# A change to a kernel

A Trainium2 kernel in raw Bass. Each change is traced through the code before it is run; then its result is given, and at the end why.

## The inputs

The reference program's inputs, by name, type and shape:

~~~text
x: float32 [2, 512, 128]
ctx_1024: float32 [2, 77, 128]
g_xattn: float32 [2]
g_ffn: float32 [2]
L0_xattn_w_sim: float32 [384]
L0_xattn_b_sim: float32 [1]
L0_xattn_W_qv: float32 [512, 128]
L0_xattn_b_qv: float32 [128]
L0_ffn_wg: float32 [128, 8]
L0_ffn_w1: float32 [8, 128, 512]
L0_ffn_b1: float32 [8, 512]
L0_ffn_w2: float32 [8, 512, 128]
L0_ffn_b2: float32 [8, 128]
L1_xattn_W_sq: float32 [128, 128]
L1_xattn_b_sq: float32 [128]
L1_xattn_W_sk: float32 [128, 128]
L1_xattn_b_sk: float32 [128]
L1_xattn_W_sv: float32 [128, 128]
L1_xattn_b_sv: float32 [128]
L1_xattn_W_so: float32 [128, 128]
L1_xattn_b_so: float32 [128]
L1_xattn_W_cq: float32 [128, 128]
L1_xattn_b_cq: float32 [128]
L1_xattn_W_ck: float32 [128, 128]
L1_xattn_b_ck: float32 [128]
L1_xattn_W_cv: float32 [128, 128]
L1_xattn_b_cv: float32 [128]
L1_xattn_W_co: float32 [128, 128]
L1_xattn_b_co: float32 [128]
L1_xattn_W_ff1: float32 [128, 512]
L1_xattn_b_ff1: float32 [512]
L1_xattn_W_ff2: float32 [512, 128]
L1_xattn_b_ff2: float32 [128]
L1_xattn_g_ln1: float32 [128]
L1_xattn_b_ln1: float32 [128]
L1_xattn_g_ln2: float32 [128]
L1_xattn_b_ln2: float32 [128]
L1_xattn_g_ln3: float32 [128]
L1_xattn_b_ln3: float32 [128]
L1_ffn_Wg: float32 [128, 24]
L1_ffn_W1: float32 [24, 128, 512]
L1_ffn_b1: float32 [24, 512]
L1_ffn_W2: float32 [24, 512, 128]
L1_ffn_b2: float32 [24, 128]
L1_ffn_ln_hid_w: float32 [4, 512]
L1_ffn_ln_hid_b: float32 [4, 512]
L1_ffn_ln_out_w: float32 [128]
L1_ffn_ln_out_b: float32 [128]
~~~

## The kernel

This version passes the check below. Parts that the changes do not touch are left out, as marked.

~~~python
from contextlib import ExitStack
import concourse.bass as bass
from concourse import mybir
F32 = mybir.dt.float32
BF16 = mybir.dt.bfloat16
U32 = mybir.dt.uint32
ALU = mybir.AluOpType
ACT = mybir.ActivationFunctionType
AX = mybir.AxisListType
P = 128
D = 128
B, SEQ = 2, 512
TB = SEQ // P
T = B * TB
N = B * SEQ
J = 77
NH, HD = 16, 8
HG = NH // 4
QK_SCALE = HD ** -0.5
E0, C0 = 8, 256
F0 = 512
E1, NG, C1 = 24, 4, 22
M1 = NG * C1
CG = E1 * C1
F1 = 512
KP = 96
BIG = 1e30
SKIP = 1e6
LN_EPS = 1e-5
MOE_EPS = 1e-6
V_BSQ, V_BSK, V_BCQ, V_BCK, V_BFF1, V_LN1, V_LN2, V_LN3, V_B1 = 0, 1, 2, 3, 4, 8, 10, 12, 14
NV = V_B1 + E0 * F0 // P
(R_QV, R_SV, R_SO, R_CV, R_CO, R_FF2, R_LNW, R_LNB) = range(8)
(W_SQ, W_SK, W_SV, W_SO, W_CQ, W_CK, W_CV, W_CO) = range(8)
MU = 4 * 8
LEAD = 44
class Chain:
    def __init__(self, eng, sem):
        self.eng, self.sem, self.n = eng, sem, 0
    def step(self, ins):
        ins.then_inc(self.sem, 1)
        self.n += 1
        return self.n
    def wait(self, n=None):
        self.eng.wait_ge(self.sem, self.n if n is None else n)
    def link(self, ins):
        self.step(ins)
        self.wait()
def flamingo_kernel(nc, a, out):
    ctx = ExitStack()
    with ctx:
        def sb(name, shape, dt=F32):
            return ctx.enter_context(nc.sbuf_tensor(name, shape, dt))
        def sem(name):
            return ctx.enter_context(nc.semaphore(name))
        def sems(name, n):
            return [sem(f"{name}{i}") for i in range(n)]
# ... lines 58 to 67 left out
        def r1(start, n, parts=P):
            return R1[0:parts, start:start + n]
# ... lines 70 to 84 left out
        Q9 = r1(0, 8192).bitcast(BF16).rearrange("p (h t) -> p h t", h=NH)
        K9 = r1(8192, 8192).bitcast(BF16).rearrange("p (h t) -> p h t", h=NH)
# ... lines 87 to 90 left out
        PT = [r1(8192 * b, 8192, J).rearrange("p (h t) -> p h t", h=NH) for b in range(B)]
        PC = 8 * J
# ... lines 93 to 101 left out
        ring = [R2[0:M1, 512 * i:512 * i + 512] for i in range(4)]
        R3 = sb("R3", [P, B * NH * J])
        kbd = R3[:, :].rearrange("p (b h j) -> p b h j", b=B, h=NH)
        slots1T = R3[:, 0:E1 * M1]
        hid1T = [R3[:, 4 * M1 * i:4 * M1 * (i + 1)].rearrange("p (f c) -> p f c", f=4) for i in range(4)]
        t1 = sb("t1", [P, T, D])
        t2 = sb("t2", [P, T, D])
        t3 = sb("t3", [P, T, D])
        xn = sb("xn", [P, T, D])
        xT = sb("xT", [P, N])
        attn = sb("attn", [P, T, D])
        attnT = sb("attnT", [P, N])
        flat = lambda tile: tile[:, :, :].rearrange("p t d -> p (t d)")
        x2, xres, xa = t1, t2, t3
        qf, kf = flat(attn), attnT[:, :]
        combT = attnT[0:E1, :]
        ident = sb("ident", [P, P])
        ones_f = sb("ones_f", [P, P])
        ones_b = sb("ones_b", [P, P], BF16)
        before = sb("before", [P, P], BF16)
        rev = sb("rev", [P, E1])
        group_row = sb("group_row", [P, T])
        head_of = sb("head_of", [P, NH])
        zeros = sb("zeros", [P, 528])
        wsim_row = sb("wsim_row", [3, P])
        wsim = sb("wsim", [P, 3])
        vrow = sb("vrow", [NV, P])
        vcol = sb("vcol", [P, NV])
        bias = sb("bias", [P, 8, D])
        gates = sb("gates", [P, 4])
        tg = sb("tg", [P, 6])
        bsim = sb("bsim", [1, 1])
        wx = sb("wx", [P, 8, D])
        wg0 = sb("wg0", [P, E0])
        wg1 = sb("wg1", [P, E1])
        ff1 = sb("ff1", [P, 512])
        ff2 = sb("ff2", [P, 4, D])
        cx = sb("cx", [J, B, D])
        cxT = sb("cxT", [P, B * J])
        imgT = sb("imgT", [P, B * J])
        rT = sb("rT", [P, B * J])
        simrow = sb("simrow", [1, B * J])
        kcT = sb("kcT", [P, B * J])
        vaug = sb("vaug", [P, T, NH, HD + 1])
        vcaug = sb("vcaug", [J, B, NH, HD + 1])
        st6 = sb("st6", [P, T, 6])
        mv = sb("mv", [P, T, 2])
        var_eps = sb("var_eps", [P, 2, T])
        std = sb("std", [P, 2, T])
# ... lines 151 to 158 left out
        mparts = R0[0:MU, 4096:4096 + HG * 3 * P // 2].bitcast(BF16).rearrange("p (g i c) -> p g i c", g=HG, i=3)
        rden = sb("rden", [P, NH])
        rdl = sb("rdl", [P, T * E1])
        rkey = sb("rkey", [P, T * E1])
# ... lines 163 to 171 left out
        ps = ctx.enter_context(nc.psum_tensor("ps", [P, 8, 512], F32))
        bank = lambda i: ps[:, i, :]
        disp0_d = nc.dram_tensor("disp0_d", (E0 * C0, D), F32).ap()
        y0_d = nc.dram_tensor("y0_d", (E0 * C0, D), F32).ap()
        qk_d = nc.dram_tensor("qk_d", (2, 3, P, N), BF16).ap()
        h1_d = nc.dram_tensor("h1_d", (E1 * M1, F1), F32).ap()
        disp2_d = nc.dram_tensor("disp2_d", (E1 * M1, F1), F32).ap()
        y1_d = nc.dram_tensor("y1_d", (E1 * M1, D), F32).ap()
        pool_self, dve_self, act_self = sem("pool_self"), sem("dve_self"), sem("act_self")
        consts = sem("consts")
        ld_x, ld_cx, ld_vec, ld_gate = sem("ld_x"), sem("ld_cx"), sem("ld_vec"), sem("ld_gate")
        ld_wqv, ld_bias, ld_wx, ld_w0 = sem("ld_wqv"), sem("ld_bias"), sem("ld_wx"), sem("ld_w0")
        ld_ff, ld_hid, ld_W1, ld_W2 = sem("ld_ff"), sem("ld_hid"), sem("ld_W1"), sem("ld_W2")
        zeroed = sem("zeroed")
        ln_stats, ln_std, ln_out, ln_tp, xT_ready = (
            sem("ln_stats"), sem("ln_std"), sem("ln_out"), sem("ln_tp"), sem("xT_ready"))
        tanh_ready, vcol_ready = sem("tanh_ready"), sem("vcol_ready")
        cx_tp, cxT_ready, rT_ready, simrow_mm, simrow_ready = (
            sem("cx_tp"), sem("cxT_ready"), sem("rT_ready"), sem("simrow_mm"), sem("simrow_ready"))
        sim_mm, simmax, sim_sub, sim_exp, sim_norm = (
            sem("sim_mm"), sem("simmax"), sem("sim_sub"), sem("sim_exp"), sem("sim_norm"))
        mrow_tp, mrow_max, mrow_mm, batt_sub, batt_exp, batt_mm = (
            sem("mrow_tp"), sem("mrow_max"), sem("mrow_mm"), sem("batt_sub"), sem("batt_exp"), sem("batt_mm"))
        simT_tp, simT_ready, hq_mm, hqT_ready, prodT_ready, w14_ready, hcq_mm, x1_ready = (
            sem("simT_tp"), sem("simT_ready"), sem("hq_mm"), sem("hqT_ready"), sem("prodT_ready"),
            sem("w14_ready"), sem("hcq_mm"), sem("x1_ready"))
        logits_mm, route_sub, route_exp, onehot, loc_mm, rows_ready = (
            sem("logits_mm"), sem("route_sub"), sem("route_exp"), sem("onehot"), sem("loc_mm"), sem("rows_ready"))
        kc_mm, kc_ready, kbd_ready, vc_ready = sem("kc_mm"), sem("kc_ready"), sem("kbd_ready"), sem("vc_ready")
        scattered, ld_slots = sem("scattered"), sems("ld_slots", 4)
        slots0_tp, slots0T_ready, h0_mm, h0_act, h0_dve, y0_mm, y0_row, y0_wr = (
            sem("slots0_tp"), sem("slots0T_ready"), sem("h0_mm"), sem("h0_act"), sem("h0_dve"),
            sem("y0_mm"), sem("y0_row"), sem("y0_wr"))
        gathered = sems("gathered", T)
        x2_ready = sem("x2_ready")
        qk_mm, v_mm, qk_ready, qk_parts, v_ready = (
            sem("qk_mm"), sem("v_mm"), sem("qk_ready"), sem("qk_parts"), sem("v_ready"))
        part_wr = sems("part_wr", 6)
        ld_qk, ld_max = sems("ld_qk", 2), sems("ld_max", HG)
        s1_mm, s1_max, max_tp, max_neg, max_parts = (
            sem("s1_mm"), sem("s1_max"), sem("max_tp"), sem("max_neg"), sem("max_parts"))
        s2_mm, s2_exp, pv_mm, oT_ready, o_tp, o_norm = (
            sem("s2_mm"), sem("s2_exp"), sem("pv_mm"), sem("oT_ready"), sem("o_tp"), sem("o_norm"))
        attn_tp, attnT_ready, proj_mm, xa_ready = sem("attn_tp"), sem("attnT_ready"), sem("proj_mm"), sem("xa_ready")
        qc_mm, qc_ready, c_mm, c_sub, c_exp, c_tp, c_PT, c_pv = (
            sem("qc_mm"), sem("qc_ready"), sem("c_mm"), sem("c_sub"), sem("c_exp"), sem("c_tp"), sem("c_PT"), sem("c_pv"))
        ff_mm, ff_gelu, ff2_mm, x4_ready = sem("ff_mm"), sem("ff_gelu"), sem("ff2_mm"), sem("x4_ready")
        y_parts, slot_onehot, disp_mm = sem("y_parts"), sem("slot_onehot"), sem("disp_mm")
        slots1T_ready, h1_mm, h1_act, h1_dve = (
            sem("slots1T_ready"), sem("h1_mm"), sem("h1_act"), sem("h1_dve"))
        ring_dma = sems("ring_dma", 4)
        comb_ready, comb_tp, combT_ready, hb_mm, hvar, hstd, hid_ready = (
            sem("comb_ready"), sem("comb_tp"), sem("combT_ready"), sem("hb_mm"), sem("hvar"), sem("hstd"),
            sem("hid_ready"))
        hid1_tp, hid1_act, hid1_dve, y1_mm, y1_act, y1_dve, y1_wr = (
            sem("hid1_tp"), sem("hid1_act"), sem("hid1_dve"), sem("y1_mm"),
            sem("y1_act"), sem("y1_dve"), sem("y1_wr"))
        ob_mm, out_ready, out_done = (
            sem("ob_mm"), sem("out_ready"), sem("out_done"))
        N_VEC, N_BIAS, N_WX = 12, 9, 10
        row = lambda v: v.rearrange("(a d) -> a d", a=1)
        block = ctx.enter_context(nc.Block())
        @block.sync
        def _(sp):
# ... lines 236 to 242 left out
            sp.dma_start(wqv, a["L0_xattn_W_qv"].rearrange("(k p) n -> p k n", p=P)).then_inc(ld_wqv, 16)
            for r, name in enumerate(("L0_xattn_b_qv", "L1_xattn_b_sv", "L1_xattn_b_so", "L1_xattn_b_cv", "L1_xattn_b_co",
                                      "L1_xattn_b_ff2", "L1_ffn_ln_out_w", "L1_ffn_ln_out_b")):
                sp.dma_start(bias[:, r, :], row(a[name]).to_broadcast([P, D])).then_inc(ld_bias, 16)
            sp.dma_start(b2_0.rearrange("p e d -> p (e d)"),
                         row(a["L0_ffn_b2"].rearrange("e d -> (e d)")).to_broadcast([P, E0 * D])).then_inc(ld_bias, 16)
            sp.dma_start(wg0[:, :], a["L0_ffn_wg"]).then_inc(ld_wx, 16)
            sp.dma_start(wg1[:, :], a["L1_ffn_Wg"]).then_inc(ld_wx, 16)
            for w, name in enumerate(("sq", "sk", "sv", "so", "cq", "ck", "cv", "co")):
                sp.dma_start(wx[:, w, :], a["L1_xattn_W_" + name]).then_inc(ld_wx, 16)
            for name, r in (("b_sq", V_BSQ), ("b_sk", V_BSK), ("b_cq", V_BCQ), ("b_ck", V_BCK),
                            ("g_ln1", V_LN1), ("b_ln1", V_LN1 + 1), ("g_ln2", V_LN2), ("b_ln2", V_LN2 + 1),
                            ("g_ln3", V_LN3), ("b_ln3", V_LN3 + 1)):
                sp.dma_start(vrow[r:r + 1, :], row(a["L1_xattn_" + name])).then_inc(ld_vec, 16)
            sp.dma_start(vrow[V_BFF1:V_BFF1 + 4, :], a["L1_xattn_b_ff1"].rearrange("(k d) -> k d", k=4)).then_inc(ld_vec, 16)
            sp.dma_start(vrow[V_B1:NV, :], a["L0_ffn_b1"].rearrange("e (k f) -> (e k) f", f=P)).then_inc(ld_vec, 16)
            sp.wait_ge(consts, 1)
            sp.dma_start(disp0_d.rearrange("(p a) d -> p (a d)", p=P).rearrange("p (a z) -> p a z", z=512),
                         zeros[:, 0:512].unsqueeze(1).to_broadcast([P, 4, 512])).then_inc(zeroed, 16)
            sp.dma_start(w1_0, a["L0_ffn_w1"].rearrange("e m h -> m e h")).then_inc(ld_w0, 16)
            sp.dma_start(w2_0, a["L0_ffn_w2"].rearrange("e (k f) m -> f (e k) m", f=P)).then_inc(ld_w0, 16)
            sp.dma_start(ff1[:, :], a["L1_xattn_W_ff1"]).then_inc(ld_ff, 16)
            sp.dma_start(ff2[:, :, :], a["L1_xattn_W_ff2"].rearrange("(k f) m -> f k m", f=P)).then_inc(ld_ff, 16)
            z = zeros[:, :].unsqueeze(1)
            sp.dma_start(disp2_d.rearrange("r d -> (r d)").rearrange("(p a z) -> p a z", p=P, z=528),
                         z.to_broadcast([P, 16, 528])).then_inc(zeroed, 16)
            sp.wait_ge(scattered, 16 * 2 * T)
            for c in range(4):
                sp.dma_start(slots0[:, 4 * c:4 * c + 4, :],
                             disp0_d[512 * c:512 * c + 512, :].rearrange("(a p) d -> p a d", p=P)).then_inc(ld_slots[c], 16)
            for e in range(E0):
                sp.wait_ge(y0_row, e + 1)
                sp.dma_start(y0_d[C0 * e:C0 * e + C0, :].rearrange("(a p) d -> p a d", p=P),
                             yrow0[:, 2 * e:2 * e + 2, :]).then_inc(y0_wr, 16)
            sp.wait_ge(x2_ready, T)
            ones_src = ones_b[72:75, :].unsqueeze(1)
            zsrc = lambda lo: zeros[lo:KP, 0:512].bitcast(BF16).unsqueeze(1).to_broadcast([KP - lo, NH, N])
            sp.dma_start(Q9[72:KP, :, :], zsrc(72)).then_inc(ld_qk[0], 16)
            sp.dma_start(K9[75:KP, :, :], zsrc(75)).then_inc(ld_qk[0], 16)
            sp.dma_start(K9[72:75, :, :].rearrange("p h (u q) -> p (h u) q", q=P),
                         ones_src.to_broadcast([3, NH * T, P])).then_inc(ld_qk[0], 16)
            def load_packed(hg, which, part):
                packed = (Q9, K9)[which]
                for c in ((3 * part, 3 * part + 1, 3 * part + 2) if which == 0 else (part, part + 3, part + 6)):
                    src = qk_d[which, part].rearrange("(h d) t -> d h t", d=HD)[:, hg, :]
                    sp.dma_start(packed[8 * c:8 * c + 8, hg, :], src).then_inc(ld_qk[min(hg.start, 1)], 16)
            first, rest = slice(0, 4), slice(4, NH)
            for which, part in ((0, 0), (1, 0), (0, 1), (0, 2), (1, 1), (1, 2)):
                sp.wait_ge(part_wr[3 * which + part], 16)
                load_packed(first, which, part)
            for which in range(2):
                for part in range(3):
                    load_packed(rest, which, part)
            for hg in range(HG):
                sp.wait_ge(max_parts, hg + 1)
                for i in range(3):
                    sp.dma_start(Q9[72 + i:73 + i, 4 * hg:4 * hg + 4, :].rearrange("p h (t q) -> p (h t) q", q=P),
                                 mparts[:, hg, i, :]).then_inc(ld_max[hg], 16)
            sp.dma_start(lnw_h, a["L1_ffn_ln_hid_w"].rearrange("g f -> (g f)").rearrange("(a d) -> a d", a=1)
                         .to_broadcast([P, NG * F1]).rearrange("p (g f) -> p g f", g=NG)).then_inc(ld_hid, 16)
            sp.dma_start(lnb_h, a["L1_ffn_ln_hid_b"].rearrange("g f -> (g f)").rearrange("(a d) -> a d", a=1)
                         .to_broadcast([P, NG * F1]).rearrange("p (g f) -> p g f", g=NG)).then_inc(ld_hid, 16)
            sp.wait_ge(o_norm, 4 * HG)
            sp.dma_start(W1, a["L1_ffn_W1"].rearrange("e m h -> m e h")).then_inc(ld_W1, 16)
            sp.dma_start(W2, a["L1_ffn_W2"].rearrange("e (k f) m -> f (e k) m", f=P)).then_inc(ld_W2, 16)
            sp.wait_ge(ff2_mm, 2)
            sp.dma_start(b1_1, a["L1_ffn_b1"]).then_inc(ld_hid, 16)
            sp.dma_start(b2_1, a["L1_ffn_b2"]).then_inc(ld_hid, 16)
            for e in range(E1):
                sp.wait_ge(h1_dve if e % 2 else h1_act, e // 2 + 1)
                sp.dma_start(h1_d[M1 * e:M1 * (e + 1), :], ring[e % 4]).then_inc(ring_dma[e % 4], 16)
            sp.wait_ge(scattered, 2 * 16 * 2 * T)
            for i in range(E1 + 4):
                if i < E1:
# ... lines 317 to 319 left out
                if i >= 4:
                    e = i - 4
                    sp.wait_ge(y1_act if e % 2 else y1_dve, e // 2 + 1)
                    sp.dma_start(y1_d[M1 * e:M1 * (e + 1), :], yrow1[:, e, :]).then_inc(y1_wr, 16)
            for b in range(B):
# ... lines 325 to 328 left out
        def _(pool):
            me = Chain(pool, pool_self)
            g = nc.gpsimd
            g.memset(zeros[:, :], 0.0).then_inc(consts, 1)
            me.step(g.memset(ident[:, :], 0.0))
            me.step(g.memset(ones_f[:, :], 1.0))
            me.step(g.memset(ones_b[:, :], 1.0))
            me.step(g.memset(head_of[:, :], 1.0))
            me.link(g.memset(before[:, :], 1.0))
            me.step(g.affine_select(out=ident[:, :], in_=ident[:, :], compare_op=ALU.not_equal, fill=1.0, base=0,
                                    pattern=[[-1, P]], channel_multiplier=1))
            me.step(g.affine_select(out=before[:, :], in_=before[:, :], compare_op=ALU.is_gt, fill=0.0, base=0,
                                    pattern=[[1, P]], channel_multiplier=-1))
            me.link(g.affine_select(out=head_of[:, :], in_=head_of[:, :], compare_op=ALU.is_ge, fill=0.0, base=0,
                                    pattern=[[-HD, NH]], channel_multiplier=1))
            me.step(g.affine_select(out=head_of[:, :], in_=head_of[:, :], compare_op=ALU.is_ge, fill=0.0, base=HD - 1,
                                    pattern=[[HD, NH]], channel_multiplier=-1))
            me.step(g.iota(rev[:, :], [[-1, E1]], base=32, channel_multiplier=0, allow_small_or_imprecise_dtypes=True))
            me.step(g.iota(group_row[:, :].rearrange("p (b s) -> p b s", b=B), [[0, B], [C1, TB]], base=0,
                           channel_multiplier=0, allow_small_or_imprecise_dtypes=True))
            me.step(g.memset(vaug[:, :, :, HD], 1.0))
            g.memset(vcaug[:, :, :, HD], 1.0).then_inc(consts, 1)
            def scatter(rows, index, dst, last_row):
                for t in range(T):
                    for k in range(2):
                        g.indirect_dma_start(dst, bass.IndirectOffsetOnAxis(ap=index[:, k, t:t + 1], axis=0), rows[:, t, :],
                                             None, bounds_check=last_row, oob_is_err=False).then_inc(scattered, 16)
            def gather(into, index, src, t):
                for k in range(2):
                    g.indirect_dma_start(into[:, t, k, :], None, src,
                                         bass.IndirectOffsetOnAxis(ap=index[:, k, t:t + 1], axis=0)).then_inc(gathered[t], 16)
            pool.wait_ge(rows_ready, 1)
            pool.wait_ge(zeroed, 32)
            scatter(xn, srow[0], disp0_d, E0 * C0 - 1)
            pool.wait_ge(kc_ready, 1)
            for b in range(B):
                ins = g.tensor_tensor(kbd[:, b], kcT[:, b * J:(b + 1) * J].unsqueeze(1).to_broadcast([P, NH, J]),
                                      head_of[:, :].unsqueeze(2).to_broadcast([P, NH, J]), ALU.mult)
            ins.then_inc(kbd_ready, 1)
            pool.wait_ge(y0_wr, 16 * E0)
            for t in range(T):
                gather(got0, grow[0], y0_d, t)
            for u in range(HG):
                pool.wait_ge(max_neg, u + 1)
                me.link(g.tensor_copy(mparts[:, u, 0, :], mneg[:, :]))
                me.link(g.tensor_tensor(mneg[:, :], mneg[:, :], mparts[:, u, 0, :], ALU.subtract))
                me.link(g.tensor_copy(mparts[:, u, 1, :], mneg[:, :]))
                g.tensor_tensor(mparts[:, u, 2, :], mneg[:, :], mparts[:, u, 1, :], ALU.subtract).then_inc(max_parts, 1)
            me.link(g.iota(slot_iota, [[1, CG]], base=0, channel_multiplier=0, allow_small_or_imprecise_dtypes=True))
            rest = [flat(t2), yparts[:, 2, :, :].rearrange("p t d -> p (t d)")]
            for i, left in enumerate((flat(xn), flat(t2))):
                pool.wait_ge(y_parts, 2 * i + 1)
                g.tensor_tensor(rest[i], left, yparts[:, i, :, :].rearrange("p t d -> p (t d)"),
                                ALU.subtract).then_inc(y_parts, 1)
            pool.wait_ge(rows_ready, 2)
            for r in range(4):
                pool.wait_ge(ring_dma[r], 16 * (E1 // 4))
            for t in range(T + 3):
                if t < T:
                    gather(got1, grow[1], h1_d, t)
                if t >= 3:
                    pool.wait_ge(hid_ready, t - 2)
                    for k in range(2):
                        g.indirect_dma_start(disp2_d, bass.IndirectOffsetOnAxis(ap=srow[1][:, k, t - 3:t - 2], axis=0),
                                             hsum[:, t - 3, :], None, bounds_check=E1 * M1 - 1,
                                             oob_is_err=False).then_inc(scattered, 16)
            pool.wait_ge(y1_wr, 16 * E1)
            for t in range(T):
                gather(got2, grow[1], y1_d, t)
        @block.scalar
        def _(act):
            s = nc.scalar
            def evac_xT(i, v):
                for b in range(B):
                    act.wait_ge(ln_tp, 2 * i + b + 1)
                    dst = xT[:, b * SEQ:(b + 1) * SEQ]
                    if v is None:
                        s.copy(dst, bank(b)).then_inc(xT_ready, 1)
                    else:
                        s.activation(dst, bank(b), ACT.Identity, bias=vcol[:, v + 1:v + 2],
                                     scale=vcol[:, v:v + 1]).then_inc(xT_ready, 1)
            def std_of(i, k=1):
                for b in range(B):
                    half = slice(b * TB, (b + 1) * TB)
                    act.wait_ge(ln_stats, 2 * i + b + 1)
                    s.activation(std[:, 0:k, half], var_eps[:, 0:k, half], ACT.Sqrt).then_inc(ln_std, 1)
# ... lines 415 to 422 left out
            for b in range(B):
                act.wait_ge(simT_tp, b + 1)
                s.copy(simT[:, b * SEQ:(b + 1) * SEQ], ps[0:J, 6 + b, :]).then_inc(simT_ready, 1)
            for b in range(B):
                act.wait_ge(hq_mm, b + 1)
                s.copy(hqT[:, b * SEQ:(b + 1) * SEQ], bank(b)).then_inc(hqT_ready, 1)
            def route_exps(i, E):
                act.wait_ge(route_sub, i + 1)
                s.activation(rtmp[:, 0:T * E], rdl[:, 0:T * E], ACT.Exp)
                s.activation(rs[:, 1, :], rs[:, 0, :], ACT.Exp).then_inc(route_exp, 1)
            std_of(1)
            evac_xT(1, None)
            route_exps(0, E0)
            act.wait_ge(cx_tp, 2)
            s.copy(vcol[:, :], ps[:, 7, 0:NV]).then_inc(vcol_ready, 1)
            act.wait_ge(vcol_ready, 1)
            act.wait_ge(kc_mm, 1)
            s.activation(kcT[:, :], ps[:, 0, 0:B * J], ACT.Identity, bias=vcol[:, V_BCK:V_BCK + 1]).then_inc(kc_ready, 1)
            def evac_slots0(c):
                act.wait_ge(slots0_tp, c + 1)
                s.copy(slots0T[:, 512 * c:512 * c + 512], bank(c % 2)).then_inc(slots0T_ready, 1)
            evac_slots0(0)
            for e in range(E0):
# ... lines 446 to 456 left out
            for mm, full, parts, v, bk in ((2, qf, qparts, V_BSQ, 2), (4, kf, kparts, V_BSK, 4)):
                act.wait_ge(qk_mm, mm)
                src = ps[:, bk:bk + 2, :].rearrange("p b t -> p (b t)")
                s.activation(full, src, ACT.Identity, bias=vcol[:, v:v + 1])
                s.activation(parts[:, 0, :], src, ACT.Identity, bias=vcol[:, v:v + 1]).then_inc(qk_ready, 1)
                act.wait_ge(qk_ready, mm // 2)
                act.dma_start(qk_d[mm // 2 - 1, 0], parts[:, 0, :]).then_inc(part_wr[3 * (mm // 2 - 1)], 16)
            for which, parts in enumerate((qparts, kparts)):
                for i in (1, 2):
                    act.wait_ge(qk_parts, 2 * which + i)
                    act.dma_start(qk_d[which, i], parts[:, i, :]).then_inc(part_wr[3 * which + i], 16)
            def negate_max(u):
                act.wait_ge(max_tp, u + 1)
                if u >= 1:
                    act.wait_ge(max_parts, u)
                s.activation(mneg[:, :], ps[0:MU, 7, 0:P], ACT.Copy, scale=-1.0).then_inc(max_neg, 1)
            negate_max(0)
            def evac_oT(u, produced, count):
                act.wait_ge(produced, count)
                if u >= 2:
                    act.wait_ge(o_tp, u - 1)
                s.copy(oT[u % 2], bank(6)).then_inc(oT_ready, 1)
            for st in range(8 * HG + 1):
                for idx in (2 * st, 2 * st + 1):
# ... lines 481 to 490 left out
            def evac_attnT(i):
                for b in range(B):
                    act.wait_ge(attn_tp, 2 * i + b + 1)
                    s.copy(attnT[:, b * SEQ:(b + 1) * SEQ], bank(b)).then_inc(attnT_ready, 1)
            evac_attnT(0)
            std_of(3)
# ... lines 497 to 500 left out
            def cross_exp(un):
                act.wait_ge(c_sub, un + 1)
                s.activation(pc[un % 3], pc[un % 3], ACT.Exp, scale=QK_SCALE).then_inc(c_exp, 1)
# ... lines 504 to 532 left out
            for gr in range(NG):
                act.wait_ge(disp_mm, B * (gr + 1))
                bk = 6 * (gr % 2)
                s.copy(slots1T.rearrange("p (a e m) -> p a e m", a=2, m=M1)[:, :, :, C1 * gr:C1 * (gr + 1)],
                       ps[:, bk:bk + 2, 0:CG // 2].rearrange("p a (e c) -> p a e c", c=C1)).then_inc(slots1T_ready, 1)
            for e in range(E1):
                if e % 2 == 0:
# ... lines 540 to 543 left out
            for b in range(B):
                act.wait_ge(comb_tp, b + 1)
                s.copy(combT[:, b * SEQ:(b + 1) * SEQ], ps[0:E1, b, :]).then_inc(combT_ready, 1)
            for t in range(T):
                act.wait_ge(hvar, t + 1)
# ... lines 549 to 564 left out
        def _(dve):
            me = Chain(dve, dve_self)
            v = nc.vector
            def stats(src, i, b, again=False):
                half = slice(b * TB, (b + 1) * TB)
                for t in range(b * TB, (b + 1) * TB):
                    me.step(v.bn_stats(st6[:, t, :], src[:, t, :]))
                me.wait()
                for t in range(b * TB, (b + 1) * TB):
                    me.step(v.bn_aggr(mv[:, t, :], st6[:, t, :]))
                me.wait()
                if again:
                    me.step(v.tensor_scalar(var_eps[:, 1, half], mv[:, half, 1], 0.01 + LN_EPS, LN_EPS * LN_EPS,
                                            ALU.mult, ALU.add))
                v.tensor_scalar(var_eps[:, 0, half], mv[:, half, 1], LN_EPS, None, ALU.add).then_inc(ln_stats, 1)
            def scale_of(src, dst, i, b, again=False):
                half = slice(b * TB, (b + 1) * TB)
                dve.wait_ge(ln_std, 2 * i + b + 1)
                k = 2 if again else 1
                me.link(v.reciprocal(rstds[:, 0:k, half], std[:, 0:k, half]))
                if again:
                    me.link(v.tensor_scalar(rstds[:, :, half], rstds[:, :, half], 0.1, None, ALU.mult))
                for t in range(b * TB, (b + 1) * TB):
                    v.tensor_scalar(dst[:, t, :], src[:, t, :], mv[:, t, 0:1], rstds[:, k - 1, t:t + 1],
                                    ALU.subtract, ALU.mult).then_inc(ln_out, 1)
            def layer_norm(src, dst, i, again=False):
                for b in range(B):
                    stats(src, i, b, again)
                for b in range(B):
                    scale_of(src, dst, i, b, again)
            dve.wait_ge(ld_x, 32)
            layer_norm(x0, xn, 0)
            dve.wait_ge(cx_tp, 1)
            me.step(v.tensor_copy(cxT[:, :], ps[:, 2, 0:B * J]))
            v.tensor_copy(wsim[:, :], ps[:, 2, B * J:B * J + 3]).then_inc(cxT_ready, 1)
# ... lines 600 to 621 left out
            v.tensor_tensor(small[:, 8:16].rearrange("p (b t) -> p b t", b=B), mx.rearrange("p (b t) -> p b t", b=B),
                            ps[:, 4, 0:B].unsqueeze(2).to_broadcast([P, B, TB]), ALU.subtract).then_inc(batt_sub, 1)
            dve.wait_ge(sim_exp, 1)
            me.link(v.tensor_reduce(small[:, 24:32], simA, AX.X, ALU.add))
            me.link(v.reciprocal(small[:, 32:40], small[:, 24:32]))
            v.tensor_tensor(simA, simA, small[:, 32:40].unsqueeze(2).to_broadcast([P, T, J]), ALU.mult).then_inc(sim_norm, 1)
            dve.wait_ge(batt_mm, 1)
            me.link(v.tensor_reduce(small[:, 40:42], ps[:, 4, 8:16].rearrange("p (b t) -> p b t", b=B), AX.X, ALU.add))
# ... lines 630 to 636 left out
            for b in range(B):
                dve.wait_ge(hqT_ready, b + 1)
                half = slice(b * SEQ, (b + 1) * SEQ)
                v.tensor_tensor(prodT[:, half], hqT[:, half], xT[:, half], ALU.mult).then_inc(prodT_ready, 1)
            for b in range(B):
                dve.wait_ge(hcq_mm, b + 1)
# ... lines 643 to 665 left out
                def pte(tile):
                    return tile[:, 0:T * E].rearrange("p (t e) -> p t e", e=E)
                def over(x):
                    return x.unsqueeze(2).to_broadcast([P, T, E])
# ... lines 670 to 773 left out
            def row_max(n):
                hg, r = n // MU, n % MU
                dve.wait_ge(s1_mm, n + 1)
                col = T * (r % 4) + r // 4
                v.tensor_reduce(mcol[:, hg, col:col + 1], bank(4 + n % 2), AX.X, ALU.max).then_inc(s1_max, 1)
            def normalize(u, hg, b):
                dve.wait_ge(o_tp, u + 1)
                o = bank(7).rearrange("p (t h c) -> p t h c", t=TB, h=4)
                me.link(v.reciprocal(rden[:, :].rearrange("p (t h) -> p t h", h=4), o[:, :, :, HD]))
                v.tensor_tensor(attn[:, b * TB:(b + 1) * TB, 32 * hg:32 * hg + 32].rearrange("p t (h d) -> p t h d", h=4),
                                o[:, :, :, 0:HD],
                                rden[:, :].rearrange("p (t h) -> p t h", h=4).unsqueeze(3).to_broadcast([P, TB, 4, HD]),
                                ALU.mult).then_inc(o_norm, 1)
# ... lines 787 to 807 left out
            for un in range(2 * T):
# ... lines 809 to 815 left out
                v.tensor_tensor(pc[un % 3].rearrange("p (b h) j -> p b h j", b=2), sc,
                                m.unsqueeze(3).to_broadcast([P, 2, 4, J]), ALU.subtract).then_inc(c_sub, 1)
                dve.wait_ge(c_sub, un + 1)
                if 11 <= un < 11 + HG:
# ... lines 820 to 915 left out
        def _(pe):
            m = nc.tensor
            def tp(dst, src, k):
                return m.transpose(dst, src, ident[0:k, 0:k])
            def transpose_tiles(src, ready, first, done):
                for b in range(B):
                    for s in range(TB):
                        if ready is not None:
                            pe.wait_ge(ready, first + b * TB + s + 1)
                        ins = tp(ps[:, b, s * P:(s + 1) * P], src[:, b * TB + s, :], P)
                    ins.then_inc(done, 1)
            pe.wait_ge(consts, 2)
            pe.wait_ge(ld_cx, 32)
            for b in range(B):
                tp(ps[:, 2, b * J:(b + 1) * J], cx[:, b, :], J)
            tp(ps[:, 2, B * J:B * J + 3], wsim_row[:, :], 3).then_inc(cx_tp, 1)
            pe.wait_ge(cxT_ready, 1)
            m.matmul(ps[0:1, 3, 0:B * J], wsim[:, 1:2], cxT[:, :], start=True, stop=True).then_inc(simrow_mm, 1)
# ... lines 934 to 956 left out
            for t in range(T):
                ins = tp(ps[0:J, 6 + t // TB, (t % TB) * P:(t % TB + 1) * P], simA[:, t, :], P)
                if t % TB == TB - 1:
                    ins.then_inc(simT_tp, 1)
            for b in range(B):
                pe.wait_ge(simT_ready, b + 1)
                m.matmul(bank(b), cx[:, b, :], simT[:, b * SEQ:(b + 1) * SEQ], start=True, stop=True).then_inc(hq_mm, 1)
            pe.wait_ge(w14_ready, 1)
            for b in range(B):
                pe.wait_ge(prodT_ready, b + 1)
                for s in range(TB):
                    o = ps[:, 2 + b, s * P:(s + 1) * P]
                    c = slice((b * TB + s) * P, (b * TB + s + 1) * P)
                    m.matmul(o, xT[:, c], w14[:, b, :], start=True, stop=False)
                    m.matmul(o, hqT[:, c], wqv[:, 1, :], start=False, stop=False)
                    ins = m.matmul(o, prodT[:, c], wqv[:, 2, :], start=False, stop=True)
                ins.then_inc(hcq_mm, 1)
            transpose_tiles(xn, ln_out, T, ln_tp)
            pe.wait_ge(ld_wx, 16 * N_WX)
            for t in range(T):
                if t % TB == 0:
                    pe.wait_ge(xT_ready, 2 + t // TB + 1)
                ins = m.matmul(ps[:, 2, t * E0:(t + 1) * E0], xT[:, t * P:(t + 1) * P], wg0[:, :], start=True, stop=True)
            ins.then_inc(logits_mm, 1)
            pe.wait_ge(onehot, 1)
            o0 = [oh[k][:, 0:T * E0].rearrange("p (t e) -> p t e", e=E0) for k in range(2)]
            for k in range(2):
                loc = ps[:, 3 + k, 0:T * E0].rearrange("p (t e) -> p t e", e=E0)
                m.matmul(loc, before[:, :], o0[k], start=True, stop=False)
                for t in range(T - 1):
                    m.matmul(loc[:, t + 1:T, :], ones_b[:, :], o0[k][:, t:t + 1, :].to_broadcast([P, T - 1 - t, E0]),
                             start=False, stop=(k == 0 and t == T - 2))
                if k == 1:
                    for t in range(T):
                        ins = m.matmul(loc, ones_b[:, :], o0[0][:, t:t + 1, :].to_broadcast([P, T, E0]),
                                       start=False, stop=(t == T - 1))
            ins.then_inc(loc_mm, 1)
            pe.wait_ge(ld_vec, 16 * N_VEC)
            tp(ps[:, 7, 0:NV], vrow[:, :], NV).then_inc(cx_tp, 1)
            m.matmul(ps[:, 0, 0:B * J], wx[:, W_CK, :], imgT[:, :], start=True, stop=True).then_inc(kc_mm, 1)
            for b in range(B):
                ins = m.matmul(ps[0:J, 1, b * D:(b + 1) * D], imgT[:, b * J:(b + 1) * J], wx[:, W_CV, :], start=True, stop=True)
            ins.then_inc(kc_mm, 1)
            def slots0_transposes(c):
                pe.wait_ge(ld_slots[c], 16)
                if c == 0:
                    pe.wait_ge(kc_ready, 1)
                elif c == 1:
                    pe.wait_ge(vc_ready, 1)
                else:
                    pe.wait_ge(slots0T_ready, c - 1)
                for i in range(4):
                    ins = tp(ps[:, c % 2, i * P:(i + 1) * P], slots0[:, 4 * c + i, :], P)
                ins.then_inc(slots0_tp, 1)
            slots0_transposes(0)
            pe.wait_ge(ld_w0, 32)
            for e in range(E0 + 1):
                if e < E0:
                    if e % 2 == 0 and e // 2 + 1 < 4:
                        slots0_transposes(e // 2 + 1)
                    pe.wait_ge(slots0T_ready, e // 2 + 1)
                    for f in range(4):
                        if e >= 2 and f % 2 == 0:
                            pe.wait_ge(h0_dve if f else h0_act, e - 1)
                        elif e < 2 and f == 0:
                            pe.wait_ge(rows_ready, 1)
                        ins = m.matmul(ps[:, 2 + 2 * (e % 2) + f // 2, (f % 2) * C0:(f % 2 + 1) * C0],
                                       w1_0[:, e, f * P:(f + 1) * P], slots0T[:, e * C0:(e + 1) * C0], start=True, stop=True)
                        if f % 2:
                            ins.then_inc(h0_mm, 1)
                if e >= 1:
                    q = e - 1
                    pe.wait_ge(h0_act, q + 1)
                    pe.wait_ge(h0_dve, q + 1)
                    if q >= 2:
                        pe.wait_ge(y0_row, q - 1)
                    for r in range(2):
                        for f in range(4):
                            ins = m.matmul(ps[:, 6 + q % 2, r * D:(r + 1) * D], hid0[q % 2][:, f, r * P:(r + 1) * P],
                                           w2_0[:, 4 * q + f, :], start=(f == 0), stop=(f == 3))
                    ins.then_inc(y0_mm, 1)
            transpose_tiles(xn, ln_out, 2 * T, ln_tp)
            for w, bk in ((W_SQ, 2), (W_SK, 4)):
                for b in range(B):
                    pe.wait_ge(xT_ready, 4 + b + 1)
                    m.matmul(bank(bk + b), wx[:, w, :], xT[:, b * SEQ:(b + 1) * SEQ], start=True, stop=True).then_inc(qk_mm, 1)
            for b in range(B):
                for s in range(TB):
                    ins = m.matmul(ps[:, 6 + b, s * D:(s + 1) * D], xT[:, (b * TB + s) * P:(b * TB + s + 1) * P],
                                   wx[:, W_SV, :], start=True, stop=True)
                ins.then_inc(v_mm, 1)
            def score_row_tile(n):
                hg, r = n // MU, n % MU
                t, h = r // 4, 4 * hg + r % 4
                b = t // TB
                if n == 0:
                    pe.wait_ge(ld_qk[0], 16 * 18 + 48)
                elif n == MU:
                    pe.wait_ge(ld_qk[1], 16 * 18)
                if n >= 2:
                    pe.wait_ge(s1_max, n - 1)
                m.matmul(bank(4 + n % 2), Q9[0:KP, h, t * P:(t + 1) * P], K9[0:KP, h, b * SEQ:(b + 1) * SEQ],
                         start=True, stop=True).then_inc(s1_mm, 1)
            def max_transpose(hg, units):
                pe.wait_ge(s1_max, MU * (hg + 1))
                if units > 0:
                    pe.wait_ge(o_norm, units)
                tp(ps[0:MU, 7, 0:P], mcol[:, hg, :], P).then_inc(max_tp, 1)
            def score_pair(idx):
                st, pair = idx // 2, idx % 2
                hg, b, kt = st // 8, st % 8 // 4, st % 4
                if idx >= 2:
                    pe.wait_ge(s2_exp, idx - 1)
                for j in range(2):
                    h = 4 * hg + 2 * pair + j
                    k0 = b * SEQ + kt * P
                    ins = m.matmul(bank(2 * (idx % 2) + j), K9[0:KP, h, k0:k0 + P], Q9[0:KP, h, b * SEQ:(b + 1) * SEQ],
                                   start=True, stop=True)
                ins.then_inc(s2_mm, 1)
            def values(st):
                hg, b, kt, u = st // 8, st % 8 // 4, st % 4, st // 4
                pe.wait_ge(s2_exp, 2 * st + 2)
                if kt == 0 and u >= 1:
                    pe.wait_ge(oT_ready, u)
                for hh in range(4):
                    ins = m.matmul(ps[32 * hh:32 * hh + HD + 1, 6, :], vaug[:, b * TB + kt, 4 * hg + hh, :],
                                   probs[(2 * st + hh // 2) % 4][:, (hh % 2) * SEQ:(hh % 2 + 1) * SEQ],
                                   start=(kt == 0), stop=(kt == TB - 1))
                ins.then_inc(pv_mm, 1)
            def out_transposes(u):
                pe.wait_ge(oT_ready, u + 1)
                if u >= 1:
                    pe.wait_ge(o_norm, u)
                for s in range(TB):
                    ins = tp(ps[:, 7, s * P:(s + 1) * P], oT[u % 2][:, s * P:(s + 1) * P], P)
                ins.then_inc(o_tp, 1)
            pe.wait_ge(qk_ready, 2)
# ... lines 1094 to 1099 left out
            def row_tiles(n, count):
                for k in range(n, min(n + count, MU * HG)):
                    score_row_tile(k)
            for st in range(8 * HG + 1):
# ... lines 1104 to 1117 left out
                if st % 4 == 2 and st >= 6:
                    pe.wait_ge(max_neg, min(HG, 1 + (st + 3) // 8))
                    out_transposes(st // 4 - 1)
                row_tiles(n + 3, 1)
            out_transposes(2 * HG - 1)
            def project(i, w):
                pe.wait_ge(o_norm, 2 * HG * (i + 1))
                transpose_tiles(attn, None, 0, attn_tp)
                for b in range(B):
                    pe.wait_ge(attnT_ready, 2 * i + b + 1)
                    for s in range(TB):
                        ins = m.matmul(ps[:, 2 + b, s * D:(s + 1) * D], attnT[:, (b * TB + s) * P:(b * TB + s + 1) * P],
                                       wx[:, w, :], start=True, stop=True)
                    ins.then_inc(proj_mm, 1)
            project(0, W_SO)
            transpose_tiles(xn, ln_out, 3 * T, ln_tp)
            for b in range(B):
                pe.wait_ge(xT_ready, 6 + b + 1)
                m.matmul(bank(2 + b), wx[:, W_CQ, :], xT[:, b * SEQ:(b + 1) * SEQ], start=True, stop=True).then_inc(qc_mm, 1)
            pe.wait_ge(qc_ready, 1)
            pe.wait_ge(kbd_ready, 1)
            def cross_scores(un):
                t, half = un // 2, un % 2
                if un >= 2:
                    pe.wait_ge(c_sub, un - 1)
                for j in range(2):
                    h = 8 * half + 4 * j
                    ins = m.matmul(ps[:, 2 * (un % 2) + j, 0:4 * J], qcT[:, t * P:(t + 1) * P],
                                   kbd[:, t // TB, h:h + 4, :].rearrange("p h j -> p (h j)"), start=True, stop=True)
                ins.then_inc(c_mm, 1)
            def cross_values(b, hg):
                if hg == 0:
                    pe.wait_ge(c_PT, 16 * (b + 1))
                pe.wait_ge(oT_ready, 2 * HG + HG * b + hg)
                for hh in range(4):
                    ins = m.matmul(ps[32 * hh:32 * hh + HD + 1, 6, :], vcaug[:, b, 4 * hg + hh, :], PT[b][:, 4 * hg + hh, :],
                                   start=True, stop=True)
                ins.then_inc(c_pv, 1)
# ... lines 1156 to 1225 left out
            for e in range(E1):
                if e >= 4:
                    pe.wait_ge(h1_dve if e % 2 else h1_act, (e - 4) // 2 + 1)
                m.matmul(ps[0:M1, 2 + e % 4, :], slots1T[:, e * M1:(e + 1) * M1], W1[:, e, :],
                         start=True, stop=True).then_inc(h1_mm, 1)
# ... lines 1231 to 1244 left out
            for t in range(T):
                if t >= 4:
                    pe.wait_ge(hvar, t - 3)
                m.matmul(bank(2 + t % 4), combT[:, t * P:(t + 1) * P], b1_1[:, :], start=True, stop=True).then_inc(hb_mm, 1)
            pe.wait_ge(hid_ready, T)
            pe.wait_ge(ld_W2, 16)
            for e in range(E1 + 1):
                if e < E1:
                    pe.wait_ge(ring_dma[e % 4], 16 * (E1 // 4 + e // 4 + 1))
                    if e >= 2:
                        pe.wait_ge(hid1_dve if e % 2 else hid1_act, (e - 2) // 2 + 1)
                    for f in range(4):
                        ins = tp(ps[:, e % 2, f * M1:(f + 1) * M1], ring[e % 4][:, f * P:(f + 1) * P], M1)
                    ins.then_inc(hid1_tp, 1)
                if e >= 1:
                    q = e - 1
                    pe.wait_ge(hid1_dve if q % 2 else hid1_act, q // 2 + 1)
                    if q >= 4:
                        pe.wait_ge(y1_act if q % 2 else y1_dve, (q - 4) // 2 + 1)
                    for f in range(4):
                        ins = m.matmul(ps[0:M1, 2 + q % 4, 0:D], hid1T[q % 4][:, f, :], W2[:, 4 * q + f, :],
                                       start=(f == 0), stop=(f == 3))
                    ins.then_inc(y1_mm, 1)
def kernel(**inputs):
# ... lines 1269 to 1274 left out
    for name, value in inputs.items():
        v = _np.ascontiguousarray(value)
        arrays[f"in_{name}_dram"] = v
        args[name] = nc.dram_tensor(f"in_{name}_dram", v.shape, _mybir.dt.from_np(v.dtype), kind="ExternalInput").ap()
    out = nc.dram_tensor("out_0_dram", (2, 512, 128), _mybir.dt.float32, kind="ExternalOutput").ap()
# ... lines 1280 to 1283 left out
~~~

## The check

Each version is built for the chip and then run in the instruction-level simulator with its race detector on. The run must end, and the outputs must be finite and agree with the reference within bounds. A version can fail by a data race, a semaphore race, a deadlock, NaN or inf, wrong values, a read of memory that it has not written, or a refusal by the build. The simulator fills memory that was never written with NaN and refuses most reads of bytes that still belong to an earlier tile.

## Change 1, to the kernel above

~~~diff
--- before.py
+++ after.py
@@ -281,18 +281,20 @@
             sp.dma_start(K9[75:KP, :, :], zsrc(75)).then_inc(ld_qk[0], 16)
             sp.dma_start(K9[72:75, :, :].rearrange("p h (u q) -> p (h u) q", q=P),
                          ones_src.to_broadcast([3, NH * T, P])).then_inc(ld_qk[0], 16)
-            def load_packed(hg, which, part):
-                packed = (Q9, K9)[which]
-                for c in ((3 * part, 3 * part + 1, 3 * part + 2) if which == 0 else (part, part + 3, part + 6)):
-                    src = qk_d[which, part].rearrange("(h d) t -> d h t", d=HD)[:, hg, :]
-                    sp.dma_start(packed[8 * c:8 * c + 8, hg, :], src).then_inc(ld_qk[min(hg.start, 1)], 16)
-            first, rest = slice(0, 4), slice(4, NH)
-            for which, part in ((0, 0), (1, 0), (0, 1), (0, 2), (1, 1), (1, 2)):
-                sp.wait_ge(part_wr[3 * which + part], 16)
-                load_packed(first, which, part)
+            def load_packed(which, c, heads, n):
+                src = (qk_d[0, c].unsqueeze(0).to_broadcast([3, P, N]) if which == 0 else qk_d[1])
+                src = src.rearrange("i (d h) t -> i d h t", d=HD)[:, :, heads, :].rearrange("i d h t -> i d (h t)")
+                sp.dma_start((Q9, K9)[which][24 * c:24 * c + 24, heads, :].rearrange("r h t -> r (h t)"), src).then_inc(ld_qk[n], 16)
+            for part in range(3):
+                sp.wait_ge(part_wr[part], 16)
+                load_packed(0, part, slice(0, 4), 0)
+            for part in range(3):
+                sp.wait_ge(part_wr[3 + part], 16)
+            for part in range(3):
+                load_packed(1, part, slice(0, 4), 0)
             for which in range(2):
                 for part in range(3):
-                    load_packed(rest, which, part)
+                    load_packed(which, part, slice(4, NH), 1)
             for hg in range(HG):
                 sp.wait_ge(max_parts, hg + 1)
                 for i in range(3):
~~~

### Trace

1. The diff has one hunk, inside the `@block.sync` program.
 - `load_packed(hg, which, part)` becomes `load_packed(which, c, heads, n)`. It reads DRAM `qk_d` and writes `Q9`/`K9` rows 24c to 24c+23 in one DMA instead of three DMAs of 8 rows, and increments `ld_qk[n]` by 16.
 - The source split changes from `"(h d) t -> d h t"` to `"i (d h) t -> i d h t"`, followed by a merge of h and t.
 - The six interleaved waits on `part_wr[3 * which + part]` become three Q waits, each with its load, then three K waits, then three K loads for heads 0 to 3.
 - The second batch uses `slice(4, NH)` and `ld_qk[1]`.
 - No line outside the sync program is changed, so the waits on `ld_qk` in the tensor program remain.

2. Destination rows. For Q the old chunk list for part p was 3p, 3p+1, 3p+2, which is rows 24p to 24p+23, each chunk holding part p. The new call writes the same rows from `qk_d[0, c]` broadcast three times: the same row-to-part map. For K the old chunks for part p were p, p+3, p+6. The new call with c writes chunks 3c, 3c+1, 3c+2 from parts 0, 1, 2, so chunk p+3c holds part p. That map is also the same. The rows run 0 to 71 and stay clear of the fills at `Q9[72:KP]`, `K9[75:KP]` and `K9[72:75]`. No two of these DMAs overlap.

3. Do the new source reads come after their writers? `qk_d[which, part]` is written by the scalar queue with `.then_inc(part_wr[3 * which + part], 16)`. Q part 0 is read after `sp.wait_ge(part_wr[0], 16)`, part 1 after `part_wr[1]`, part 2 after `part_wr[2]`. K reads all three parts in each DMA, and the loop `sp.wait_ge(part_wr[3 + part], 16)` completes for 3, 4 and 5 before the first K load. Each semaphore has one DMA of 16, and the Trainium skill's DMA page states that the full 16 means that all data landed. The loads of heads 4 to 15 follow in program order on the same sequencer, behind all six waits. The DRAM ordering closes.

4. Is the operand form expressible? With `D` = 128 rows split as d=8 by h=16, h steps one row of N=1024 and t steps 1, so heads 0 to 3 merge to 4096 contiguous elements and heads 4 to 15 to 12288. The destination heads are likewise adjacent: each of the 16 heads takes 1024 bf16. The source is [3, 8, 4096] and the destination [24, 4096]; both have 98304 elements. Whether the builder insists on equal rank is a question. The passing max load pairs a destination of [1, 32, 128] with `mparts[:, hg, i, :]` of [32, 128], so at least one rank difference is taken there, though a unit dim is a weaker case. The printed lines do not settle this further; a build refusal remains a minor possibility. The partition stays dim 0 of the SBUF side, with later steps inside the row. Descriptor counts are small, far from 65,535 per engine.

5. Does the new split read the same head data? The old row for head h, dimension d is 8h+d. The new row is 16d+h. For h=1, d=0 the old row is 8 and the new row is 1, which is head 0, dimension 1. `wx[:, W_SQ, :]` and `wx[:, W_SK, :]` are loaded in plain column order from `a["L1_xattn_W_" + name]`, and the vectors `b_sq` and `b_sk` plainly too, so rows of `qk_d` keep the order in which the projection produces them. The output is still written per head as `attn[..., 32 * hg:32 * hg + 32]` with `(h d)`. The scores would therefore pair other channels per head: a value fault, if execution reaches an output.

6. How many increments reach `ld_qk[0]`? Fills: three DMAs, giving 48. First-batch Q: three DMAs, 48 more, total 96. First-batch K: three DMAs, 48 more, total 144. The second batch passes n=1, so nothing more arrives. Before the change the batch had six calls of three DMAs: 18 × 16 = 288, plus 48 = 336.

7. What does the reader ask for? In `score_row_tile(n)`, at n=0: `pe.wait_ge(ld_qk[0], 16 * 18 + 48)`, that is 336. The largest value now is 144. The question is whether another increment of `ld_qk[0]` could exist: the name appears in the printed sync fills and `load_packed`; the max loads go to `ld_max[hg]`, a separate list. The omitted sync ranges lie at its beginning and near its end, not in the packed loads. The passing count of 336 is met exactly by the 21 old DMAs, so no hidden increment formed part of it.

8. The same for `ld_qk[1]`: six DMAs give 96, while `pe.wait_ge(ld_qk[1], 16 * 18)` at n=MU=32 asks for 288. This is a second shortfall, behind the first.

9. Following the stall. The tensor queue stops before its first `s1_mm` increment. `row_max(0)` on the vector queue waits `s1_mm` >= 1, so `s1_max` stays 0. `max_transpose(0, ...)` sits behind the stuck tensor queue, so `max_tp` does not rise and `negate_max(0)` holds the scalar queue. GpSimd waits at `pool.wait_ge(max_neg, 1)`. Sync, having issued all its packed loads, waits at `sp.wait_ge(max_parts, 1)`. No queue can raise `ld_qk[0]`, so nothing releases the tensor queue.

10. Could a race or a bad read come before the stall? The new DMAs write the same `Q9`/`K9` regions after the same `x2_ready` wait as the old ones, and their readers are the score matmuls, which never start. Moving all K loads behind the K part waits only delays them. The reordered elements are all written rows of `qk_d`, so no NaN source appears. Nothing printed fails earlier.

11. Weighing. The semaphore shortfall, 144 against 336, holds on every schedule and blocks all five queues. The head permutation of step 5 would give wrong scores, but it lies behind the stall. The unequal DMA ranks could at most turn this into a refusal at build. The forecast is a run that hangs at the first score row tile.

Verdict before the run: it deadlocks (chance of passing: 2 in 100).

### Result

The version deadlocked.

~~~text
DeadlockException: Deadlock detected!
simulate(): machine quiescent with 70 timeline(s) still parked — deadlock:
  core 0 I-142: parked on SemWait { wait: SyncWait { sync_type: semaphore, id: 201, ant_name: Some("max_parts"), wait_mode: sem_ge_imm, wait_value: Some(1), wait_reg: None }, receive_overhead_ns: 0 }
  core 0 I-1589: parked on SemWait { wait: SyncWait { sync_type: semaphore, id: 197, ant_name: Some("s1_mm"), wait_mode: sem_ge_imm, wait_value: Some(1), wait_reg: None }, receive_overhead_ns: 7 }
  core 0 I-2946: parked on SemWait { wait: SyncWait { sync_type: semaphore, id: 191, ant_name: Some("ld_qk0"), wait_mode: sem_ge_imm, wait_value: Some(336), wait_reg: None }, receive_overhead_ns: 29 }
[cut]
~~~

## Trying a fix

Steps 6 and 7 found it: the parked wait on `ld_qk0` for 336 exceeds the 144 supplied, and `s1_mm` and `max_parts` park behind it. Step 8's `ld_qk[1]` needs 96. Step 5's row order is mended too, at the writes of `qk_d`, keeping the merged loads.

~~~diff
--- before.py
+++ after.py
@@ -463,9 +463,11 @@
                 s.activation(parts[:, 0, :], src, ACT.Identity, bias=vcol[:, v:v + 1]).then_inc(qk_ready, 1)
                 act.wait_ge(qk_ready, mm // 2)
-                act.dma_start(qk_d[mm // 2 - 1, 0], parts[:, 0, :]).then_inc(part_wr[3 * (mm // 2 - 1)], 16)
+                act.dma_start(qk_d[mm // 2 - 1, 0].rearrange("(d h) t -> h d t", d=HD),
+                              parts[:, 0, :]).then_inc(part_wr[3 * (mm // 2 - 1)], 16)
             for which, parts in enumerate((qparts, kparts)):
                 for i in (1, 2):
                     act.wait_ge(qk_parts, 2 * which + i)
-                    act.dma_start(qk_d[which, i], parts[:, i, :]).then_inc(part_wr[3 * which + i], 16)
+                    act.dma_start(qk_d[which, i].rearrange("(d h) t -> h d t", d=HD),
+                                  parts[:, i, :]).then_inc(part_wr[3 * which + i], 16)
             def negate_max(u):
                 act.wait_ge(max_tp, u + 1)
@@ -1053,7 +1055,7 @@
                 b = t // TB
                 if n == 0:
-                    pe.wait_ge(ld_qk[0], 16 * 18 + 48)
+                    pe.wait_ge(ld_qk[0], 16 * 6 + 48)
                 elif n == MU:
-                    pe.wait_ge(ld_qk[1], 16 * 18)
+                    pe.wait_ge(ld_qk[1], 16 * 6)
                 if n >= 2:
                     pe.wait_ge(s1_max, n - 1)
~~~

The waits become 144 and 96, each the full total of its semaphore, so no load is left uncounted. Projection row 8h+d now lands in `qk_d` row 16d+h, where the merged load looks for it. The new risk is the store, a [16, 8, 1024] DRAM side against [128, 1024] in SBUF; the loads already built with such an unequal rank. A left-out reader of `qk_d` is unlikely. Chance of passing: 88 in 100.

The patched version passed the check.

The run confirms that the waits at 144 and 96 open and that the outputs agree; it was not made on a chip. The patch cures the stall and keeps every merged load. It gives up the plain row order of `qk_d`, which the two stores now permute. No run tested the store hunks alone, so the need for them rests on the code. Permuting the projection columns and biases instead might serve as well.

## Why change 1 failed

The rule, from the code and the message, is that a wait above the sum of all increments never opens. Before the change, 18 loads and three fills met the total exactly. A chip would hang too; the Trainium skill's page on debugging hangs lists unsatisfiable semaphore waits as a cause.

A second rule comes from the code: the reads of a DRAM buffer must place each row where the writes put it, whatever row order the two sides agree on. Before the change the plain stores matched the `(h d)` split of the loads.

The trace in hindsight. The forecast was right. Steps 6, 7 and 9 decided it. Step 8 recounts correctly but was never reached.

Step 4 left open whether the builder takes the [3, 8, 4096] source against a [24, 4096] destination; the failing version was built and simulated, and the patched version keeps those lines, so that doubt is settled. Step 5's head permutation follows from the code of the failing version, though no run shows its values; the patched version does not have it. Step 7 ruled out a hidden increment in left-out lines from the old total of 336 alone. With a wait for at least 336 that total does not exclude further increments; the parked wait in the message shows that fewer than 336 arrived.

To carry over. When a change merges or splits DMAs that raise a shared semaphore, recount the increments for each semaphore and compare them with every wait on it, in the other engines' programs too. When it also changes a row order in the reads, check that the producer of those rows changes with it.
